# A change to a kernel

A Trainium2 kernel in raw Bass. Each change is traced through the code before it is run; then its result is given, and at the end why.

## The inputs

From the reference program:

~~~python
kernel_name = 'mk_flamingo_gated_d2_seqx_r4_040c79'
~~~

The reference program's inputs, by name, type and shape:

~~~text
x: float32 [2, 1024, 256]
ctx_768: float32 [2, 154, 192]
g_xattn: float32 [2]
g_ffn: float32 [2]
L0_xattn_Wq: float32 [256, 1024]
L0_xattn_Wk: float32 [192, 1024]
L0_xattn_Wv: float32 [192, 1024]
L0_xattn_Wo: float32 [1024, 256]
L0_xattn_bo: float32 [256]
L0_ffn_W1: float32 [8, 256, 1024]
L0_ffn_b1: float32 [8, 1024]
L0_ffn_W2: float32 [8, 512, 256]
L0_ffn_b2: float32 [8, 256]
L0_ffn_Wr: float32 [256, 8]
L0_ffn_br: float32 [8]
L1_xattn_Wq: float32 [256, 1024]
L1_xattn_Wk: float32 [192, 1024]
L1_xattn_Wv: float32 [192, 1024]
L1_xattn_Wout: float32 [1024, 256]
L1_xattn_bout: float32 [256]
L1_ffn_cn_w1: float32 [256, 256]
L1_ffn_cn_b1: float32 [256]
L1_ffn_cn_w2: float32 [256, 128]
L1_ffn_cn_b2: float32 [128]
L1_ffn_cn_w3: float32 [128, 64]
L1_ffn_cn_b3: float32 [64]
L1_ffn_cn_w4: float32 [64, 1]
L1_ffn_cn_b4: float32 [1]
L1_ffn_gc_w1: float32 [256, 128]
L1_ffn_gc_b1: float32 [128]
L1_ffn_gc_w2: float32 [128, 64]
L1_ffn_gc_b2: float32 [64]
L1_ffn_gc_w3: float32 [64, 1]
L1_ffn_gc_b3: float32 [1]
L1_ffn_adaptive_range: float32 [1]
~~~

## The kernel

This version passes the check below. Parts that the changes do not touch are left out, as marked.

~~~python
from contextlib import ExitStack
import numpy as np
import concourse.bass as bass
from concourse import mybir
F32 = mybir.dt.float32
F32R = mybir.dt.float32r
U32 = mybir.dt.uint32
ALU = mybir.AluOpType
ACT = mybir.ActivationFunctionType
AX = mybir.AxisListType
P = 128
EPS = 1e-5
# ... lines 13 to 29 left out
def flamingo(nc, t_in, out):
    B, S, D = t_in["x"].shape
    T = B * S
    NT = T // P
    DK = D // P
    _, NKEY, DC = t_in["ctx_768"].shape
    CK = DC // 2
    KEYS = B * NKEY
    INNER = t_in["L0_xattn_Wq"].shape[1]
    NC = INNER // P
# ... lines 40 to 42 left out
    L0 = Attention(0, 4, NKEY, 32, 64 ** -0.5,
                   [(0, 1, True, 0, 0, 0), (1, 2, True, 0, 0, 0), (2, 3, True, 0, 0, 0), (3, 4, True, 0, 0, 1),
                    (4, 5, True, 0, 1, 1), (5, 7, False, 1, 1, 1), (7, 8, True, 1, 1, 1)])
    L1 = Attention(1, 2, KEYS, 64, 1.5 * 128 ** -0.5,
# ... lines 47 to 49 left out
    PAIR = 2 * P
# ... lines 51 to 55 left out
    with ExitStack() as ctx:
# ... lines 57 to 59 left out
        def sem(name):
            if name not in sems:
                sems[name] = ctx.enter_context(nc.semaphore(name))
            return sems[name]
        banks = ctx.enter_context(nc.psum_tensor("banks", [P, 8, 512], F32))
# ... lines 65 to 78 left out
        ctxT = sb("ctxT", [CK, 2, KEYS])
# ... lines 80 to 82 left out
        before = sb("before", [P, P])
# ... lines 84 to 91 left out
        L1_SIZE = DK * INNER + NC * 3 * P + NC * KEYS + NC * D
        HIGH_AT = W1_SIZE - (L1_SIZE - DK * INNER)
        cw_low, = split_parts(HIGH_AT - DK * 2 * D, cw_low=[P, DK, 2 * D])
        V_high, K_high, Wo_high = split_parts(HIGH_AT, V_high=[P, NC, 3, P], K_high=[P, NC, KEYS], Wo_high=[P, NC, D])
# ... lines 96 to 104 left out
        V0_high1, Wq0_high, xT0_low = split_parts(W2_SIZE, V0_high1=[P, NC, V0_WIDTH], Wq0_high=[P, DK, INNER],
# ... lines 106 to 108 left out
        class Region:
            def __init__(self, name, size):
                self.buffer, self.at = sb(name, [P, size]), 0
            def part(self, n, pattern="p n -> p n", rows=P, dt=F32, **dims):
                view = self.buffer[0:rows, self.at:self.at + n]
# ... lines 114 to 120 left out
        Wq_low, V_low, K_low, Wo_low = split_parts(L1_AT, Wq_low=[P, DK, INNER], V_low=[P, NC, 3, P], K_low=[P, NC, KEYS],
# ... lines 122 to 133 left out
        K0 = reg_a.part(2 * NC * 308, "p (b c n) -> p b c n", b=2, c=NC)
        reg_a.at = V0_AT + NC * V0_WIDTH
        probs = reg_a.part(2 * 640, "p (r n) -> p r n", r=2)
        q0 = reg_a.part(NC * PAIR, "p (c n) -> p c n", c=NC)
# ... lines 138 to 141 left out
        ctx_rem = reg_a.part(4 * P, "p (k b n) -> p k b n", rows=CK, k=2, b=2)
# ... lines 143 to 160 left out
        K1 = reg_a.part(NC * KEYS, "p (c n) -> p c n", c=NC)
# ... lines 162 to 166 left out
        Wk1 = reg_a.part(2 * INNER, "p (k n) -> p k n", rows=CK, k=2)
        reg_a.at = 2 * NC * KEYS
        TURNED = KEYS - 2 * P + KEYS
        Wv1 = reg_a.part(2 * INNER, "p (k n) -> p k n", rows=CK, k=2)
        ctx_shifted = reg_a.part(2 * TURNED, "p (k n) -> p k n", rows=CK, k=2)
        ctx_sum = reg_a.part(2, rows=CK)
        assert reg_a.at <= 2 * NC * KEYS + NC * 3 * P
# ... lines 174 to 186 left out
        Wq0_low, o0T_low = split_parts(4 * INNER, Wq0_low=[P, DK, INNER], o0T_low=[P, NC, PAIR])
        reg_b = Region("region_b", 8704)
        Wk = reg_b.part(2 * INNER, "p (k n) -> p k n", rows=CK, k=2)
        Wv = reg_b.part(2 * INNER, "p (k n) -> p k n", rows=CK, k=2)
        Wq = reg_b.part(DK * INNER, "p (k n) -> p k n", k=DK)
# ... lines 192 to 216 left out
        b1_rows = reg_b.part(P, rows=E * 2 * HK)
        assert reg_b.at <= 8704
        at = [0]
        def late(n, pattern="p n -> p n", rows=P, **dims):
            view = w1_region[0:rows, at[0]:at[0] + n]
# ... lines 222 to 226 left out
        cw3, cw4 = late(64), late(1, rows=64)
        cb1, cb2, cb3, cb4 = late(2), late(1), late(1, rows=64), late(1)
        gw1 = late(DK * 128, "p (k n) -> p k n", k=DK)
        gw2, gw3 = late(64), late(1, rows=64)
        gb1, gb2, gb3 = late(1), late(1, rows=64), late(1)
        reach = late(1)
        gw3_wide = late(P, rows=64)
        mean_sb = late(4, "p (k b) -> p k b", k=DK)
        g1, g2, g3 = late(2), late(2, rows=64), late(2)
# ... lines 236 to 245 left out
        both = late(2 * NT, "p (q t) -> p q t", q=2)
# ... lines 247 to 290 left out
        scores = banks[:, 0:4, :].rearrange("p (r u) n -> p r u n", r=2)
# ... lines 292 to 296 left out
        Wq_parts = ((Wq0_high, Wq0_low), (Wq_high, Wq_low))
# ... lines 298 to 308 left out
        def load_queries(eng, layer):
            src = t_in[f"L{layer}_xattn_Wq"].rearrange("(k p) n -> p k n", p=P)
            eng.dma_start((Wq, Wq1)[layer], src).then_inc(sem("qo_in1" if layer else "wq_in0"), 16)
# ... lines 312 to 317 left out
        def kv_units():
            units = [("k", c, 0) for c in range(NC)]
            units += [(kind, b, half) for b in range(2) for kind in "vr" for half in range(2)]
            return units
        KV0 = len(kv_units())
        def kv_bank(n):
            return banks[:, n % 4] if n < NC else banks[:, 4 + (n - NC) % 3]
        def pe_kv(pe, units):
            pe.wait_ge(sem("wk_in0"), 16)
            for n in units:
                kind, a, half = kv_units()[n]
# ... lines 329 to 331 left out
                if n >= (4 if n < NC else NC + 3):
                    pe.wait_ge(sem("kv_sb"), n - (3 if n < NC else 2))
                    if n < NC:
                        pe.wait_ge(sem("kv_high"), n - 3)
                bank = kv_bank(n)
                for k in range(2):
                    if kind == "k":
                        o, l, r = bank[:, 0:KEYS], Wk[:, k, a * P:(a + 1) * P], ctxT[:, k, :]
                    else:
                        r = Wv[:, k, half * 512:(half + 1) * 512]
                        start = a * NKEY
                        l = ctxT[:, k, start:start + P] if kind == "v" else ctx_rem[:, k, a, :]
                        o = bank
                    mm = pe.matmul(o, l, r, start=(k == 0), stop=(k == 1))
                mm.then_inc(sem("kv_ps"), 1)
# ... lines 347 to 353 stand in the diff
            rows = slice(32 * j, 32 * (j + 1))
            return part[rows, half * 4 + j // 2:half * 4 + 4:2, 192 + j % 2 * 64:192 + j % 2 * 64 + 64]
        def rest_bank(bank, j):
            return bank[32 * j:32 * (j + 1), :].rearrange("p (g h n) -> p g h n", g=2, h=4)[:, :, j, :]
        def dve_kv(dve, L, units):
            for n in units:
                kind, a, half = kv_units()[n]
                bank = kv_bank(n)
                if kind == "k":
                    dve.wait_ge(sem("kv_ps"), n + 1)
                    last = dve.tensor_scalar_mul(head_keys(a, 0), keys_of(bank, 0), L.scale)
                elif kind == "v":
                    high, low = V0[a]
                    dve.wait_ge(sem("kv_high"), n + 1)
                    last = dve.tensor_tensor(whole_values(low, half), bank.rearrange("p (c i n) -> p c i n", c=4, i=2),
                                             whole_values(high, half).bitcast(F32), ALU.subtract)
                else:
                    high, low = V0[a]
                    dve.wait_ge(sem("kv_high"), n + 1)
                    for j in range(4):
                        last = dve.tensor_tensor(rest_values(low, half, j), rest_bank(bank, j),
                                                 rest_values(high, half, j).bitcast(F32), ALU.subtract)
                last.then_inc(sem("kv_sb"), 1)
        def act_kv(act, L, units):
            for n in units:
                kind, a, half = kv_units()[n]
                bank = kv_bank(n)
                act.wait_ge(sem("kv_ps"), n + 1)
                if kind == "k":
                    last = act.activation(head_keys(a, 1), keys_of(bank, 1), ACT.Copy, scale=L.scale)
                elif kind == "v":
                    last = act.copy(whole_values(V0[a][0], half), bank.rearrange("p (c i n) -> p c i n", c=4, i=2))
                else:
                    for j in range(4):
                        last = act.copy(rest_values(V0[a][0], half, j), rest_bank(bank, j))
                last.then_inc(sem("kv_high"), 1)
        KV1_UNITS = [("v", 0, 0), ("v", 0, 1)] + [("k", c, 0) for c in range(NC)] + [("v", 1, 0), ("v", 1, 1)] + \
            [("r", 0, half) for half in range(2)]
# ... lines 392 to 394 left out
        def pe_kv1(pe, units):
            for n in units:
                kind, a, half = KV1_UNITS[n]
# ... lines 398 to 403 left out
                keys = slice(0, KEYS) if a % 2 else slice(TURNED - KEYS, TURNED)
                bank = banks[:, KV1_BANKS[n]]
                for k in range(2):
                    if kind == "k":
                        mm = pe.matmul(bank[:, 0:KEYS], Wk1[:, k, a * P:(a + 1) * P], ctx_shifted[:, k, keys],
                                       start=(k == 0), stop=(k == 1))
                    else:
                        left = ctxT[:, k, a * P:(a + 1) * P] if kind == "v" else ctx_rem1[:, k, :]
                        mm = pe.matmul(bank, left, Wv1[:, k, half * 512:(half + 1) * 512], start=(k == 0), stop=(k == 1))
                mm.then_inc(sem("kv1_ps"), 1)
        def act_kv1(act, units):
            for n in units:
                kind, a, half = KV1_UNITS[n]
                act.wait_ge(sem("kv1_ps"), n + 1)
                bank = banks[:, KV1_BANKS[n]]
                if kind == "k":
                    last = act.activation(K1[:, a, :], bank[:, 0:KEYS], ACT.Copy, scale=L1.scale)
                elif kind == "v":
                    last = act.copy(V1[:, half * 4:half * 4 + 4, a, :], bank.rearrange("p (c n) -> p c n", c=4))
                else:
                    act.wait_ge(sem("v_zero"), 1)
                    for j in range(2):
                        rows = slice(64 * j, 64 * j + 64)
                        last = act.copy(V1[rows, half * 4 + j:half * 4 + 4:2, 2, :],
                                        bank[rows, :].rearrange("p (g j n) -> p g j n", g=2, j=2)[:, :, j, :])
# ... lines 429 to 446 left out
        def pe_pair_q(pe, L, g):
            (W_high, W_low), (x_high, x_low) = Wq_parts[L.index], xT_parts[L.index]
            for u in range(2):
                cols = slice((2 * g + u) * P, (2 * g + u + 1) * P)
                for k in range(DK):
                    mm = pe_split(pe, misc_ps[:, u * PAIR:(u + 1) * PAIR], (W_high[:, k, cols], W_low[:, k, cols]),
                                  (x_high[:, k, :], x_low[:, k, :]), k == 0, k == DK - 1)
            mm.then_inc(sem("q2_ps"), 1)
        def pe_pair_scores(pe, L, n, b):
            g, rows = n // 2, slice(n % 2 * P, (n % 2 + 1) * P)
# ... lines 457 to 463 stand in the diff
            mm.then_inc(sem("s_ps"), 1)
        def pe_pair_probsT(pe, L, n):
            row = normed if L is L0 else probs_row[:, n % 2]
            for m in range(5):
                mm = pe.transpose(probsT_ps[:, m * P:(m + 1) * P], row[:, m * P:(m + 1) * P], ident[:])
            mm.then_inc(sem("pt_ps"), 1)
        def pe_pair_pv(pe, L, g, u, b):
            c = 2 * g + u
            p_high, p_low = pT_parts[L.index]
            for i in range(3):
                if L is L0:
                    m = 2 * u + i if i < 2 else 4
                    cols = slice(64 * i, 64 * i + P) if i < 2 else slice(192, 192 + P)
# ... lines 477 to 484 left out
        def pe_pair_out(pe, L, r, bank, chunks, groups_done):
            (o_high, o_low), (W_high, W_low) = oT_parts[L.index], Wo_parts[L.index]
            rows = slice(r * P, (r + 1) * P)
            for c in chunks:
                if c == NC - 2:
                    pe.wait_ge(sem("o2_sb"), L.groups + groups_done)
                mm = pe_split(pe, bank[:, 0:D], (o_high[:, c, rows], o_low[:, c, rows]), (W_high[:, c, :], W_low[:, c, :]),
# ... lines 492 to 494 left out
        def pe_pairs(pe, L):
            t0, s0, x0, g0 = L.tiles, L.steps, L.pairs, L.groups
            if L is L0:
# ... lines 498 to 500 left out
            if L is L0:
                pe_kv(pe, range(4, NC))
                pe.wait_ge(sem("Wq0_split"), 2)
# ... lines 504 to 507 left out
            if L is L0:
                pe.wait_ge(sem("kv_sb"), NC)
                pe.wait_ge(sem("kv_high"), NC)
            else:
                pe.wait_ge(sem("l1_low"), 2)
            pe.wait_ge(sem("q2_sb"), g0 + 1)
            pe_pair_scores(pe, L, 0, 0)
            pe_pair_q(pe, L, 1)
            if L is L0:
                pe_pair_scores(pe, L, 1, 0)
                pe_kv(pe, range(NC, KV0))
            else:
                pe.wait_ge(sem("l1_low"), 4)
            def emit(i, first, last, before=None, batch=None, after=None):
                group = g0 + 4 * i
                def transposes(n):
                    s = 8 * i + n
                    if not (first and n == 0):
                        pe.wait_ge(sem("p_norm"), s0 + s)
                        if not (first and n == 1):
                            pe.wait_ge(sem("pt2_low"), s0 + s - 1)
                        pe_pair_probsT(pe, L, (n - 1) % 8)
                def next_scores(n):
                    s = 8 * i + n
                    if not (last and n == 7) and not (first and n == 0 and L is L0):
                        if n % 2 == 1:
                            pe.wait_ge(sem("q2_sb"), g0 + 4 * i + (n + 1) // 2 + 1)
                        if not (first and n == 0):
                            pe.wait_ge(sem("p_exp"), s0 + s)
                        pe_pair_scores(pe, L, (n + 1) % 8, after if n == 7 else batch)
                def values(n):
                    s = 8 * i + n
                    if n % 2 == 1 and not (first and n == 1):
                        pe.wait_ge(sem("pt2_low"), s0 + s - 1)
                        if not (first and n == 3):
                            pe.wait_ge(sem("o2_sb"), group + n // 2 - 1)
                        if first and n == 3 and L is L0:
                            pe.wait_ge(sem("kv_sb"), KV0)
                        pe_pair_pv(pe, L, (n // 2 - 1) % 4, 0, before if n < 3 else batch)
                    if n % 2 == 0 and not (first and n in (0, 2)):
                        pe_pair_pv(pe, L, (n // 2 - 2) % 4, 1, before if n < 3 else batch)
                next_scores(0)
                transposes(0)
                pe.wait_ge(sem("q2_sb"), g0 + 4 * i + 2)
                pe_pair_q(pe, L, 2)
                values(0)
                next_scores(1)
                transposes(1)
                pe.wait_ge(sem("q2_sb"), g0 + 4 * i + 3)
                pe_pair_q(pe, L, 3)
                values(1)
                next_scores(2)
                transposes(2)
                if not first:
                    pe.wait_ge(sem("q2_sb"), g0 + 4 * i + 4)
                    if is_body(i, 1):
                        if L is L0:
# ... lines 565 to 606 left out
            pe.wait_ge(sem("p_norm"), s0 + STEPS)
# ... lines 608 to 623 left out
        def stats_of(dve, t, which, slot=None):
            into = stats[:, t, :] if slot is None else loop_stats[:, slot, :]
            dve.bn_stats(into, tile_of(x, t)).then_inc(sem(f"stats_{which}"), 1)
        def aggregate(dve, t, which, count, signal=True, slot=None):
            if count is not None:
                dve.wait_ge(sem(f"stats_{which}"), count)
            into = mean_var[:, t] if slot is None else moments[:, slot]
            a = dve.bn_aggr(into, stats[:, t, :] if slot is None else loop_stats[:, slot, :])
            if signal:
                a.then_inc(sem(f"var_{which}"), 1)
        def pool_rstd(pool, t, n, which, count, slot=None):
            at = slice(t, t + n) if isinstance(t, int) else bass.ds(t, n)
            source = mean_var[:, at] if slot is None else moments[:, slot:slot + 1]
            pool.wait_ge(sem(f"var_{which}"), count)
            pool.tensor_tensor(mean_var[:, at], source, zero_eps[:, :].unsqueeze(1).broadcast_to([P, n, 2]), ALU.add)\
                .then_inc(sem(f"shift_{which}"), 1)
            pool.wait_ge(sem(f"shift_{which}"), count)
            pool.tensor_tensor(rstd[:, at], mean_var[:, at, 1], minus_half[:, 0:n], ALU.pow)\
                .then_inc(sem(f"rstd_{which}"), 1)
# ... lines 643 to 649 left out
        def dve_normalize(dve, t, into):
            dve.tensor_scalar(into[:], tile_of(x, t), column_of(mean_var[:, :, 0], t), column_of(rstd, t),
                              ALU.subtract, ALU.mult).then_inc(sem("xn_ready"), 1)
# ... lines 653 to 660 left out
        def W2_rest(dve, piece, count):
            dve.wait_ge(sem("W2_high"), count)
            dve.tensor_tensor(tile_of(W2_low_part, piece), tile_of(W2, piece), tile_of(W2_high_part, piece).bitcast(F32),
                              ALU.subtract).then_inc(sem("W2_split"), 1)
# ... lines 665 to 670 left out
        def last_stats(dve, L):
# ... lines 672 to 675 left out
            for t in (NT - 2, NT - 1):
                aggregate(dve, t, "out", t0 + t + 1, t == NT - 1)
        def dve_pairs(dve, L):
            t0, s0, x0, g0 = L.tiles, L.steps, L.pairs, L.groups
            o0 = OUT * L.index
            def mixed_pair(t):
# ... lines 682 to 687 left out
                for n in (t, t + 1):
                    aggregate(dve, n, "in", NT + t + 2, n == t + 1)
            def pair_q_rest(count, g):
                part = slice(2 * g, 2 * g + 2)
                dve.wait_ge(sem("q2_high"), count)
                dve.tensor_tensor(q_low[:, part, :], misc_ps.rearrange("p (u n) -> p u n", u=2),
                                  q_high[:, part, :].bitcast(F32), ALU.subtract).then_inc(sem("q2_sb"), 1)
            def pair_x_rest(count):
                high, low = xT_parts[L.index]
                dve.wait_ge(sem("xt2_high"), x0 + count)
                dve.tensor_tensor(low[:], misc_ps.rearrange("p (k n) -> p k n", k=DK),
                                  high[:].bitcast(F32), ALU.subtract).then_inc(sem("xt2_sb"), 1)
            def row_max(n, s):
# ... lines 701 to 707 stand in the diff
                dve.reciprocal(recip[:, n % 2, 0:L.hs], sums[:, n % 2, 0:L.hs]).then_inc(sem("recip_ready"), 1)
            def probsT_rest(n, s):
                high, low = pT_parts[L.index]
                dve.wait_ge(sem("pt2_high"), s0 + s + 1)
                at = slice(n % 2 * P, (n % 2 + 1) * P)
                dve.tensor_tensor(low[:, n // 2 % 2, :, at], probsT_ps[:, 0:640].rearrange("p (m n) -> p m n", m=5),
                                  high[:, n // 2 % 2, :, at].bitcast(F32), ALU.subtract).then_inc(sem("pt2_low"), 1)
            def o_rest(g, group):
                high, low = oT_parts[L.index]
                part = slice(2 * g, 2 * g + 2)
                dve.wait_ge(sem("o2_high"), g0 + group + 1)
                dve.tensor_tensor(low[:, part, :], o_ps.rearrange("p (u n) -> p u n", u=2),
                                  high[:, part, :].bitcast(F32), ALU.subtract).then_inc(sem("o2_sb"), 1)
            def part_low(n):
                raw, high, low, c = L1_PARTS[n]
                dve.wait_ge(sem("l1_high"), n + 1)
                dve.tensor_tensor(low[:, c:c + 4], raw[:, c:c + 4], high[:, c:c + 4].bitcast(F32), ALU.subtract)                    .then_inc(sem("l1_low"), 1)
            def first_layer():
                dve.wait_ge(sem("x_first"), 16)
                for t in range(4):
                    stats_of(dve, t, "in")
                for t in range(4):
                    aggregate(dve, t, "in", 4, t == 3)
# ... lines 731 to 738 stand in the diff
                reciprocals(0, 0)
                row_max(1, 1)
                dve.wait_ge(sem("x_rest"), 16)
                for n in range(NC, KV0):
                    dve_kv(dve, L, (n,))
# ... lines 744 to 752 stand in the diff
                mixed_pair(0)
                part_low(4)
                dve.wait_ge(sem("rstd_in"), 3)
                dve_normalize(dve, 0, xn)
                dve_normalize(dve, 1, xn_odd)
                pair_x_rest(1)
                part_low(5)
                pair_q_rest(1, 0)
                row_max(0, 0)
                mixed_pair(2)
                pair_q_rest(2, 1)
            if L is L0:
# ... lines 765 to 767 left out
            def emit(i, first, last, before=None, batch=None, after=None):
                for n in range(8):
                    s, t, r, g = 8 * i + n, 2 * i + n // 4, n // 4, n % 4
                    mixing = L is L1 and (not isinstance(t, int) or t + 4 < NT)
                    if g == 2 and mixing:
                        dve.wait_ge(sem("mixed"), t + 5)
                    if g == 3 and mixing:
                        dve.wait_ge(sem("stats_in"), NT + 1 + t + 4)
                    if n in (5, 7) and not first:
                        dve.wait_ge(sem("y_done"), t0 + 2 * i + n // 2 - 3)
                    if n == 6 and not first:
# ... lines 779 to 784 stand in the diff
                            row_max((n + 1) % 8, s + 1)
                    if not (first and n == 0):
                        probsT_rest((n - 1) % 8, s - 1)
                    if g < 2 and mixing:
                        mix(dve, t + 4, r, g)
                    if g == 2 and mixing:
                        stats_of(dve, t + 4, "in", slot=2 + r)
                    if g == 3 and mixing:
                        aggregate(dve, t + 4, "in", None, slot=2 + r)
                    if n in (1, 3) and not last:
                        into, m = (xn, 2 * i + 2) if n == 1 else (xn_odds[L.index], 2 * i + 3)
                        dve.wait_ge(sem("xt2_ps"), x0 + i + 1)
                        if L is L1:
                            dve.wait_ge(sem("rstd_in"), 4 if first else m + 1)
                        dve_normalize(dve, m, into)
                    if n in (5, 7) and not first:
                        stats_of(dve, 2 * i + n // 2 - 4, "out", slot=n // 2 - 2)
                    if n == 6 and not first:
                        aggregate(dve, 2 * i - 2, "out", None, slot=0)
                    if n == 0 and not (first or is_body(i, 1)):
                        aggregate(dve, 2 * i - 3, "out", None, slot=1)
                    if n in (2, 4) and L is L1 and not (first or is_body(i, 1)):
                        early = 2 * i - 4 + (n - 2) // 2
                        dve.wait_ge(sem("rstd_out"), OUT + early + 1)
# ... lines 809 to 814 stand in the diff
                        pair_x_rest(i + 2)
                    if n > 5 and not last and L is L1:
                        pair_q_rest(4 * i + n - 1, n - 6)
                    if n % 2 == 0 and not (first and n in (0, 2)):
                        o_rest((n // 2 - 2) % 4, 4 * i + n // 2 - 2)
                    if L is L0 and batch == 1 and not isinstance(i, int) and n in (2, 4, 6):
                        W2_rest(dve, 3 * i + n // 2 - 6, 3 * i + n // 2 - 15)
                    if L is L0 and last and n > 2:
                        W2_rest(dve, n + 2, n + 4)
            pair_bodies(dve, L, emit)
            dve.wait_ge(sem("stats_out"), t0 + NT - 2)
            probsT_rest(7, STEPS - 1)
            o_rest(2, GROUPS - 2)
            aggregate(dve, NT - 3, "out", None, slot=1)
            if L is L0:
# ... lines 830 to 849 left out
        def act_pairs(act, L):
            s0, x0, g0 = L.steps, L.pairs, L.groups
            def x_high(count):
                act.wait_ge(sem("xt2_ps"), x0 + count)
                act.copy(xT_parts[L.index][0][:], misc_ps.rearrange("p (k n) -> p k n", k=DK)).then_inc(sem("xt2_high"), 1)
            def pair_q_high(count, g):
                act.wait_ge(sem("q2_ps"), g0 + count)
                if L is L0:
                    act.copy(q0[:, 2 * g:2 * g + 2, :], misc_ps.rearrange("p (u n) -> p u n", u=2)).then_inc(sem("q2_sb"), 1)
                else:
                    act.copy(q_high[:, 2 * g:2 * g + 2, :], misc_ps.rearrange("p (u n) -> p u n", u=2))\
                        .then_inc(sem("q2_high"), 1)
            def probsT_high(n, s):
                act.wait_ge(sem("pt_ps"), s0 + s + 1)
                at = slice(n % 2 * P, (n % 2 + 1) * P)
                act.copy(pT_parts[L.index][0][:, n // 2 % 2, :, at], probsT_ps[:, 0:640].rearrange("p (m n) -> p m n", m=5))\
                    .then_inc(sem("pt2_high"), 1)
            def o_high(g, group):
                act.wait_ge(sem("o2_ps"), g0 + group + 1)
                act.copy(oT_parts[L.index][0][:, 2 * g:2 * g + 2, :], o_ps.rearrange("p (u n) -> p u n", u=2))\
                    .then_inc(sem("o2_high"), 1)
            def exponentials(n, s):
                act.wait_ge(sem("bias_ready"), s0 + s + 1)
                if L is L0 and not (isinstance(s, int) and s < 2):
                    act.wait_ge(sem("p_norm"), s - 1)
# ... lines 875 to 881 stand in the diff
                                       accum_out=sums[:, n % 2, u:u + 1])
                e.then_inc(sem("p_exp"), 1)
            def W2_high_piece(piece):
                act.copy(tile_of(W2_high_part, piece), tile_of(W2, piece)).then_inc(sem("W2_high"), 1)
# ... lines 886 to 903 stand in the diff
                pair_q_high(1, 0)
                act.wait_ge(sem("pads_zero"), 1)
                exponentials(0, 0)
                pair_q_high(2, 1)
                exponentials(1, 1)
                act.wait_ge(sem("v_pads"), 1)
                act.wait_ge(sem("wo_in0"), 16)
                for n in range(NC, KV0):
                    act_kv(act, L, (n,))
                    if n in (NC + 1, NC + 5):
                        part = slice((n - NC) // 4 * NC // 2, ((n - NC) // 4 + 1) * NC // 2)
                        act.copy(Wo0_high[:, part], Wo[:, part]).then_inc(sem("Wo_high"), 1)
            def second_layer():
                act.wait_ge(sem("ey_ps"), SLOTS)
                for raw, high, low, c in L1_PARTS:
                    act.copy(high[:, c:c + 4], raw[:, c:c + 4]).then_inc(sem("l1_high"), 1)
                x_high(1)
# ... lines 921 to 924 left out
            if L is L0:
# ... lines 926 to 928 left out
            def emit(i, first, last, before=None, batch=None, after=None):
                for n in range(8):
# ... lines 931 to 933 left out
                    if not (last and n == 7) and not (first and n == 0 and L is L0):
# ... lines 935 to 937 left out
                    if n == 5 and not last:
                        x_high(i + 2)
# ... lines 940 to 943 left out
                    if L is L0 and batch == 1 and not isinstance(i, int) and n in (1, 3, 5):
                        act.wait_ge(sem("w2_in"), 16)
                        W2_high_piece(3 * i + n // 2 - 5)
                    if L is L0 and last and 1 < n < 7:
                        W2_high_piece(n + 3)
            pair_bodies(act, L, emit)
            if L is L0:
# ... lines 951 to 981 left out
        def gate_bias(pool, layer):
            pool.wait_ge(sem("bo_in"), 16 * (layer + 1))
            pool.tensor_tensor(gated_bo[:], gated_bo[:], gates[:, layer:layer + 1].broadcast_to([P, D]), ALU.mult)\
                .then_inc(sem("gbo_ready"), 1)
        def pool_first(pool):
            def emit(i, first, last, before, batch, after):
                for n in range(8):
                    s = 8 * i + n
                    pool.wait_ge(sem("recip_ready"), s + 1)
                    if not (first and n == 0):
                        pool.wait_ge(sem("pt_ps"), s)
                    pr = probs[:, n % 2, :].rearrange("p (j n) -> p j n", j=4)
                    rc = recip[:, n % 2, 0:4].unsqueeze(2)
                    pool.tensor_tensor(normed[:, 0:512].rearrange("p (j n) -> p j n", j=4), pr[:, :, 0:P],
                                       rc.broadcast_to([P, 4, P]), ALU.mult)
                    pool.tensor_tensor(normed[:, 512:640].rearrange("p (j n) -> p j n", j=4), pr[:, :, P:160],
                                       rc.broadcast_to([P, 4, 32]), ALU.mult).then_inc(sem("p_norm"), 1)
                    if first:
                        pool.wait_ge(sem("Wo_high"), 2)
# ... lines 1001 to 1006 stand in the diff
                        pool_rstd(pool, 2 * i - 3, 1, "out", 2 * i - 2, slot=1)
# ... lines 1008 to 1020 stand in the diff
            pool_rstd(pool, NT - 2, 2, "out", OUT)
        def pool_pairs(pool):
            t0, s0 = NT, STEPS
            def emit(i, first, last):
                for n in range(8):
                    s, t, r, g = 8 * i + n, 2 * i + n // 4, n // 4, n % 4
                    gathering = not isinstance(t, int) or t + 5 < NT
                    pool.wait_ge(sem("recip_ready"), s0 + s + 1)
                    if g == 1 and gathering:
                        pool.wait_ge(sem("slot_now_ready"), t + 6)
                    rc = recip[:, n % 2, 0:2].unsqueeze(2).broadcast_to([P, 2, 320])
                    pool.tensor_tensor(probs1[:, n % 2], probs1[:, n % 2], rc, ALU.mult).then_inc(sem("p_norm"), 1)
                    if g == 0 and (not isinstance(t, int) or 1 <= t <= NT - 4):
                        pool_rstd(pool, t + 3, 1, "in", t + 4, slot=3 - r)
# ... lines 1035 to 1040 left out
                    if n == 1 and not (first or is_body(i, 1)):
                        pool_rstd(pool, 2 * i - 3, 1, "out", OUT + 2 * i - 2, slot=1)
                    if n == 7 and not first:
                        pool_rstd(pool, 2 * i - 2, 1, "out", OUT + 2 * i - 1, slot=0)
            gate_bias(pool, 1)
            pool_rstd(pool, 2, 2, "in", 4)
            pool.wait_ge(sem("gbo_ready"), 2)
            pair_bodies(pool, L1, emit)
            pool_rstd(pool, NT - 3, 1, "out", OUT + NT - 2, slot=1)
            pool_split(pool)
            pool_rstd(pool, NT - 2, 2, "out", 2 * OUT)
# ... lines 1052 to 1089 left out
        def pool_routing(pool):
            pool.memset(V1[:, :, 2, :], 0.0).then_inc(sem("v_zero"), 1)
            pool.wait_ge(sem("in_tile_ready"), 1)
            for c in range(TOP):
                n = slice(c * NT, (c + 1) * NT)
                pool.tensor_tensor(numbered[:, n], in_tile[:, n], token_id.unsqueeze(2).broadcast_to([P, NT, SLOTS]),
                                   ALU.mult).then_inc(sem("numbered_ready"), 1)
        def dve_routing(dve):
# ... lines 1098 to 1104 left out
            for t in range(NT):
                dve.tensor_scalar(xn_all[:, t, :], x[:, t, :], mean_var[:, t, 0:1], rstd[:, t:t + 1],
                                  ALU.subtract, ALU.mult).then_inc(sem("xe_ready"), 1)
# ... lines 1108 to 1110 left out
            rest = KEYS - 2 * P
            for to, first, keys in ((0, 2 * P, rest), (rest, 0, KEYS)):
                shifted = dve.scalar_tensor_tensor(ctx_shifted[:, :, to:to + keys],
                                                   ctx_sum.unsqueeze(2).broadcast_to([CK, 2, keys]),
                                                   -1.0 / (3 * KEYS), ctxT[:, :, first:first + keys], ALU.mult, ALU.add)
            shifted.then_inc(sem("ctx_shifted"), 1)
            for t0 in range(0, NT, 4):
                at = slice(t0, t0 + 4)
                dve.wait_ge(sem("logit_ps"), t0 + 4)
                link(dve.tensor_tensor(logits[:, at], banks[:, 4 + t0 // 4 % 2, t0 * E:(t0 + 4) * E].rearrange("p (t e) -> p t e", t=4),
                                       br[:, :].unsqueeze(1).broadcast_to([P, 4, E]), ALU.add))
# ... lines 1122 to 1128 left out
                for c in range(TOP):
                    last = dve.tensor_tensor(chosen[:, c, at], iota_e[:].unsqueeze(1).broadcast_to([P, 4, E]),
                                             top_atf[:, at, c].unsqueeze(2).broadcast_to([P, 4, E]), ALU.is_equal)
# ... lines 1132 to 1134 left out
            dve.tensor_tensor(weight[:, 0, :], top[:, :, 1], top[:, :, 0], ALU.subtract).then_inc(sem("margin_ready"), 1)
# ... lines 1136 to 1140 left out
            link(dve.tensor_tensor(tiles_cmp[:], upto[:, NT - 1, :].unsqueeze(2).broadcast_to([P, E, NT]),
                                   iota_t[:].unsqueeze(1).broadcast_to([P, E, NT]), ALU.is_gt))
            link(dve.tensor_reduce(tiles_of[:], tiles_cmp[:], AX.X, ALU.add))
            link(dve.tensor_tensor_scan(tiles_end[:], ones[:, 0:E], tiles_of[:], 0.0, ALU.mult, ALU.add))
            link(dve.tensor_tensor(owner_cmp, iota_s[0:1, :].unsqueeze(2).broadcast_to([1, SLOTS, E]),
                                   tiles_end[0:1, :].unsqueeze(1).broadcast_to([1, SLOTS, E]), ALU.is_ge))
            link(dve.tensor_reduce(owner_f[:], owner_cmp, AX.X, ALU.add))
            dve.tensor_scalar(owner[:], owner_f[:], float(E - 1), None, ALU.min).then_inc(sem("owner_ready"), 1)
            link(dve.tensor_tensor(tiles_base[:], tiles_end[:], tiles_of[:], ALU.subtract))
            link(dve.tensor_tensor(place_i[:], upto[:], totals[:], ALU.subtract))
            link(dve.tensor_tensor(place[:], place_i[:], banks[:, 4, 0:NT * E].rearrange("p (t e) -> p t e", t=NT), ALU.add))
            link(dve.scalar_tensor_tensor(place_i[:], tiles_base[:].unsqueeze(1).broadcast_to([P, NT, E]), float(P),
# ... lines 1153 to 1160 left out
            link(dve.tensor_tensor(slot_part[:, 1], slot_f[:], slot_part[:, 0], ALU.subtract))
            dve.tensor_tensor(in_tile, slot_start.unsqueeze(1).broadcast_to([P, TOP * NT, SLOTS]),
                              start_of.unsqueeze(2).broadcast_to([P, TOP * NT, SLOTS]), ALU.is_equal)\
                .then_inc(sem("in_tile_ready"), 1)
            dve.wait_ge(sem("iota16_ready"), 1)
            for n in range(TOP * NT):
                rows = dve.tensor_scalar(in_row[:, n], iota_row16, row_of[:, n:n + 1], None, ALU.is_equal)
                if n % 8 == 7:
                    rows.then_inc(sem("in_row_ready"), 1)
# ... lines 1170 to 1178 left out
        def act_routing(act):
            act.wait_ge(sem("b1_ps"), 1)
            act.copy(b1, banks[:, 5, 0:E * 2 * HK].rearrange("p (e m) -> p e m", e=E)).then_inc(sem("b1_ready"), 1)
            act_kv1(act, (0, 1))
            for t in range(NT):
# ... lines 1184 to 1186 left out
                act.copy(xeT[:, t % 4], banks[:, t % 4, 0:D].rearrange("p (k n) -> p k n", k=DK)).then_inc(sem("xet_sb"), 1)
# ... lines 1188 to 1238 left out
        def pe_experts(pe):
# ... lines 1240 to 1246 left out
            def hidden(r, i):
                pe.wait_ge(sem(f"w1_in{r}"), 16 * (i + 1))
                for part in range(2):
                    for m in range(HK):
                        cols = slice(part * H + m * P, part * H + (m + 1) * P)
# ... lines 1252 to 1278 left out
        def act_experts(act):
            act.wait_ge(sem("owner_ready"), 1)
            def evacuate_x(j, r):
                act.wait_ge(sem("xgt_ps"), j + 1)
                act.copy(xgT[:, r], misc_ps[:, 0:D].rearrange("p (k n) -> p k n", k=DK)).then_inc(sem("xgt_sb"), 1)
# ... lines 1284 to 1290 left out
            def act_high(j, r, reused):
# ... lines 1292 to 1294 left out
                act.copy(actT_high[:, r], act_sum).then_inc(sem("act_high"), 1)
            def query_high(n):
                act.copy(Wq_high_parts[:, n], Wq1_parts[:, n]).then_inc(sem("query_high"), 1)
# ... lines 1298 to 1314 left out
        def dve_experts(dve):
# ... lines 1316 to 1329 left out
            def act_low(j, r):
                dve.wait_ge(sem("act_high"), j + 1)
                dve.tensor_tensor(actT_low[:, r], act_sum, actT_high[:, r].bitcast(F32), ALU.subtract)\
# ... lines 1333 to 1348 left out
        def pool_experts(pool):
# ... lines 1350 to 1364 left out
            def emit(i):
                for j, r in body_tiles(i):
# ... lines 1367 to 1375 left out
                    if query_part(j) is not None:
                        n = query_part(j)
                        pool.wait_ge(sem("query_high"), n + 1)
                        pool.tensor_tensor(Wq_low_parts[:, n], Wq1_parts[:, n], Wq_high_parts[:, n].bitcast(F32),
                                           ALU.subtract).then_inc(sem("query_low"), 1)
# ... lines 1381 to 1415 left out
        def is_body(i, n):
            return isinstance(i, int) and i == n
# ... lines 1418 to 1436 left out
        def pe_uv(pe, j, t):
# ... lines 1438 to 1444 left out
            rows = slice(t * P, (t + 1) * P)
            for k in range(DK):
                mm = pe_split(pe, banks[:, uv_bank(j, t), :], (curT_high[:, j, k, rows], curT_low[:, j, k, rows]),
# ... lines 1448 to 1516 left out
        def act_turn(act, j):
            act.wait_ge(sem("turn_ps"), j + 1)
            act.copy(curT_high[:, j], banks[:, 2 * j:2 * j + 2, :]).then_inc(sem("turn_high"), 1)
        def act_coupling(act):
            act.wait_ge(sem("coupling_in"), 16 * LOADS)
            def uv(j, t):
                n = 4 * j + t
                act.wait_ge(sem("uv_ps"), n + 1)
                act.copy(U[:, n, :], banks[:, uv_bank(j, t), 0:D]).then_inc(sem("u_sb"), 1)
# ... lines 1526 to 1541 left out
            def global_layer(n):
                dst, rows, bias = ((g1, P, gb1), (g2, 64, gb2), (g3, P, half_gb3))[n]
                src = banks[0:rows, 3, 2 * n:2 * n + 2]
# ... lines 1545 to 1572 left out
        def first_cur(dve, t):
            dve.tensor_scalar(tile_of(cur, t), tile_of(x, t), column_of(mean_var[:, :, 0], t), column_of(rstd, t),
                              ALU.subtract, ALU.mult).then_inc(sem("cur_first"), 1)
        def turned_low(dve, j):
            dve.wait_ge(sem("turn_high"), j + 1)
            dve.tensor_tensor(curT_low[:, j], banks[:, 2 * j:2 * j + 2, :], curT_high[:, j].bitcast(F32), ALU.subtract)\
# ... lines 1579 to 1582 left out
        def halves(dve):
# ... lines 1584 to 1589 left out
            dve.tensor_copy(gw3_wide, gw3.broadcast_to([64, P])).then_inc(sem("gw3_wide_ready"), 1)
        def dve_coupling(dve):
# ... lines 1592 to 1619 left out
            def coefficients(j, c):
                b = j // (NB // B)
                tiles = slice(4 * j, 4 * j + 4)
# ... lines 1623 to 1658 left out
            def last_factors(j):
                coefficients(j, CYCLES - 1)
                tiles = slice(4 * j, 4 * j + 4)
                dve.tensor_tensor(last_part[:, tiles, :], turned_gains[:, tiles, :],
                                  c_up[:, CYCLES - 1, tiles].unsqueeze(2).broadcast_to([P, 4, 2]), ALU.mult)\
# ... lines 1664 to 1707 left out
        def pool_split(pool):
# ... lines 1709 to 1711 left out
            pool.tensor_tensor(cw_low[:, :, 0:D], cw1, cw_high[:, :, 0:D].bitcast(F32), ALU.subtract)\
                .then_inc(sem("cw_split"), 1)
            pool.wait_ge(sem("cw_split"), 2)
            for part in (cw_high, cw_low):
                for k in range(DK):
                    t = pool.tensor_tensor(part[:, k, D:2 * D], part[:, 1 - k, 0:D].bitcast(F32),
                                           signs[:, 4 + k:5 + k].broadcast_to([P, D]), ALU.mult)
            t.then_inc(sem("cw_split"), 1)
        def pool_coupling(pool):
            pool.wait_ge(sem("o2_ps"), 2 * GROUPS)
            for j in range(NB):
                tiles = slice(4 * j, 4 * j + 4)
                pool.wait_ge(sem("cur_first"), 4 * j + 4)
                for h in range(2):
                    src = slice(128, 256) if h == 0 else slice(0, 128)
                    half = pool.tensor_tensor(
                        turned_x[:, tiles, h * 128:(h + 1) * 128].rearrange("p t (s n) -> p t s n", s=2),
                        cur[:, tiles, src].rearrange("p t (s n) -> p t s n", s=2),
                        signs[:, 2 * h:2 * h + 2].unsqueeze(1).broadcast_to([P, 4, 2]).unsqueeze(3)
                        .broadcast_to([P, 4, 2, 64]), ALU.mult)
                half.then_inc(sem("x_turned"), 1)
        @block.sync
        def _(sp):
# ... lines 1735 to 1737 left out
            sp.dma_start(ctx_rows[0:KEYS - 256, 2], c2[256:KEYS]).then_inc(sem("ctx_in"), 16)
# ... lines 1739 to 1772 left out
        def _(pool):
# ... lines 1774 to 1805 left out
            for t in range(5):
                if t == 2:
                    pool_rstd(pool, 0, 2, "in", 3)
# ... lines 1809 to 1816 left out
        def _(act):
            act_pairs(act, L0)
# ... lines 1819 to 1823 left out
        def _(dve):
            dve.wait_ge(sem("ctxT_ps"), 1)
            dve.tensor_copy(ctxT[:, :, :], banks[0:CK, 0:2, 0:KEYS]).then_inc(sem("ctxT_ready"), 1)
            dve.wait_ge(sem("ctxT_ready"), 1)
            dve.wait_ge(sem("rem_zero"), 1)
            for j in range(4):
                for k in range(2):
                    last = dve.tensor_copy(ctx_rem[:, k, :, j * 32:j * 32 + NKEY - P],
                                           ctxT[:, k, :].rearrange("p (b n) -> p b n", b=2)[:, :, P:NKEY])
            last.then_inc(sem("rem_ready"), 1)
            for j in range(2):
                last = dve.tensor_copy(ctx_rem1[:, :, j * 76:j * 76 + KEYS - 256], ctxT[:, :, 256:KEYS])
            last.then_inc(sem("rem_ready"), 1)
            dve_pairs(dve, L0)
# ... lines 1838 to 1844 left out
        def _(pe):
            pe.wait_ge(sem("ctx_in"), 32)
            pe.wait_ge(sem("ident_ready"), 1)
            for k in range(2):
                for r in range(3):
                    n = P if r < 2 else KEYS - 256
# ... lines 1851 to 1854 left out
            pe_pairs(pe, L0)
# ... lines 1856 to 1859 left out
_INS = ["x", "ctx_768", "g_xattn", "g_ffn"] + [f"L0_xattn_{n}" for n in ("Wq", "Wk", "Wv", "Wo", "bo")] \
    + [f"L0_ffn_{n}" for n in ("W1", "b1", "W2", "b2", "Wr", "br")] \
    + [f"L1_xattn_{n}" for n in ("Wq", "Wk", "Wv", "Wout", "bout")] \
# ... lines 1863 to 1878 left out
~~~

## The check

Each version is built for the chip and then run in the instruction-level simulator with its race detector on. The run must end, and the outputs must be finite and agree with the reference within bounds. A version can fail by a data race, a semaphore race, a deadlock, NaN or inf, wrong values, a read of memory that it has not written, or a refusal by the build. The simulator fills memory that was never written with NaN and refuses most reads of bytes that still belong to an earlier tile. The race detector takes semaphore waits and drains, with what follows from them, as order. Queue order serves between TensorE's matmuls and transposes, except in the row-tile case below; on another engine it does not order a compute instruction's write after an earlier compute instruction's read, whatever the distance. It also counts as data races, when nothing orders them, two engines on one PSUM bank and 32-partition quadrant, reads included; two matmuls from different row tiles of one tiling mode into one bank and quadrant; and two Pool instructions in which different Q7 cores both read or both write the same 16 partitions, the cores being counted from each operand's start partition. A wait on an engine's compute instruction covers its earlier compute instructions. Most reads of SBUF or PSUM bytes last written under another tensor's name are refused, padding included.

## Change 1, to the kernel above

~~~diff
--- before.py
+++ after.py
@@ -347,7 +347,7 @@
         def keys_of(bank, i):
             return bank[64 * i:64 * i + 64, 0:KEYS].rearrange("p (b n) -> p b n", b=2)
         def head_keys(c, i):
-            return K0[64 * i:64 * i + 64, :, c, i * NKEY:(i + 1) * NKEY]
+            return K0[64 * i:64 * i + 64, :, c, 0:NKEY]
         def whole_values(part, half):
             return part[:, half * 4:half * 4 + 4, 0:256].rearrange("p c (i n) -> p c i n", n=P)[:, :, :, 0:64]
         def rest_values(part, half, j):
@@ -457,7 +457,10 @@
             for u in range(2):
                 c, o = 2 * g + u, scores[:, n % 2, u, 0:KEYS]
                 if L is L0:
-                    mm = pe.matmul(o, q0[:, c, rows], K0[:, b, c, :], start=True, stop=True)
+                    for i in range(2):
+                        half = slice(64 * i, 64 * i + 64)
+                        mm = pe.matmul(scores[:, n % 2, i, u * NKEY:(u + 1) * NKEY], q0[half, c, rows], K0[half, b, c, 0:NKEY],
+                                       start=True, stop=True)
                 else:
                     mm = pe_split(pe, o, (q_high[:, c, rows], q_low[:, c, rows]), (K_high[:, c, :], K_low[:, c, :]),
                                   True, True)
@@ -701,7 +704,7 @@
                 dve.wait_ge(sem("s_ps"), s0 + s + 1)
                 into, source = negmax[:, n % 2, 0:L.hs], scores[:, n % 2, :, 0:KEYS]
                 if L is L0:
-                    into, source = into.rearrange("p (u i) -> p u i", u=2), source.rearrange("p u (i n) -> p u i n", i=2)
+                    into, source = into.rearrange("p (u i) -> p i u", u=2), source.rearrange("p i (u n) -> p i u n", u=2)
                 dve.tensor_reduce(into, source, AX.X, ALU.max, negate=True).then_inc(sem("bias_ready"), 1)
             def reciprocals(n, s):
                 dve.wait_ge(sem("p_exp"), s0 + s + 1)
@@ -731,8 +734,10 @@
                 dve.wait_ge(sem("rstd_in"), 1)
                 dve_normalize(dve, 0, xn)
                 dve_normalize(dve, 1, xn_odd0)
-                dve.wait_ge(sem("k_zero"), 1)
                 dve_kv(dve, L, range(4))
+                dve.wait_ge(sem("Wq0_high"), 2)
+                dve.tensor_tensor(Wq0_low[:, 1], Wq[:, 1], Wq0_high[:, 1].bitcast(F32), ALU.subtract)\
+                    .then_inc(sem("Wq0_split"), 1)
                 pair_x_rest(1)
                 dve_kv(dve, L, range(4, NC))
                 row_max(0, 0)
@@ -744,9 +749,6 @@
                     if n >= NC + 2:
                         for t in range(2 * (n - NC), 2 * (n - NC) + 2):
                             stats_of(dve, t, "in")
-                for t in range(4, NT):
-                    aggregate(dve, t, "in", NT, t == NT - 1)
-                dve.wait_ge(sem("rstd_in"), 2)
             def second_layer():
                 for n in range(4):
                     part_low(n)
@@ -779,6 +781,8 @@
                         dve.wait_ge(sem("stats_out"), t0 + 2 * i - 1)
                     if n == 0 and not (first or is_body(i, 1)):
                         dve.wait_ge(sem("stats_out"), t0 + 2 * i - 2)
+                    if L is L0 and is_body(i, 1) and n == 1:
+                        dve.wait_ge(sem("rstd_in"), 2)
                     if not (first and n == 0 and L is L0):
                         reciprocals(n, s)
                         if not (last and n == 7):
@@ -809,6 +813,9 @@
                         first_cur(dve, early)
                     if n < 2 and L is L1:
                         pair_q_rest(4 * i + n + 3, n + 2)
+                    if first and L is L0 and n in (1, 2, 3):
+                        for m in range(4 * n, 4 * n + 4):
+                            aggregate(dve, m, "in", NT, m == NT - 1)
                     if n in (3, 5) and not first:
                         add_y(dve, L, 2 * i + n // 2 - 3, n // 2 - 1, misc_ps[:, 0:D])
                     if n == 5 and not last:
@@ -875,7 +882,7 @@
                 for u in range(L.hs):
                     if L is L0:
                         into = probs[:, n % 2, 160 * u:160 * u + NKEY]
-                        source = scores[:, n % 2, u // 2, u % 2 * NKEY:(u % 2 + 1) * NKEY]
+                        source = scores[:, n % 2, u % 2, u // 2 * NKEY:(u // 2 + 1) * NKEY]
                     else:
                         into, source = probs1[:, n % 2, u, 12 * u:12 * u + KEYS], scores[:, n % 2, u, 0:KEYS]
                     e = act.activation(into, source, ACT.Exp, bias=negmax[:, n % 2, u:u + 1],
@@ -886,18 +893,17 @@
             def first_layer():
                 act.wait_ge(sem("eps_ready"), 1)
                 zero = zero_eps[:, 0:1]
-                act.copy(K0.rearrange("p b c n -> p (b c n)"), zero.broadcast_to([P, 2 * NC * KEYS])).then_inc(sem("k_zero"), 1)
                 for high, low in V0:
                     for part in (high, low):
                         act.copy(part[:, :, 64:128], zero.unsqueeze(2).broadcast_to([P, NC, 64]))
                         z = act.copy(part[:, :, 192:320], zero.unsqueeze(2).broadcast_to([P, NC, P]))
                 z.then_inc(sem("v_pads"), 1)
-                act.wait_ge(sem("k_zero"), 1)
-                act_kv(act, L, range(4))
-                x_high(1)
+                act_kv(act, L, range(2))
                 act.wait_ge(sem("wq_in0"), 16)
                 for k in range(DK):
                     act.copy(Wq0_high[:, k], Wq[:, k]).then_inc(sem("Wq0_high"), 1)
+                    act_kv(act, L, (2 + k,))
+                x_high(1)
                 act_kv(act, L, range(4, NC))
                 act.wait_ge(sem("gates_in"), 32)
                 act.activation(gates[:], gates[:], ACT.Tanh).then_inc(sem("gates_ready"), 1)
@@ -1001,6 +1007,8 @@
                         pool.wait_ge(sem("kv_ps"), KV0)
                         pool.tensor_tensor(Wo0_low[:, n], Wo[:, n], Wo0_high[:, n].bitcast(F32), ALU.subtract)\
                             .then_inc(sem("Wo_split"), 1)
+                    if first and n == 5:
+                        pool_rstd(pool, 4, NT - 4, "in", 2)
                     if n in (5, 7):
                         x_and_bias(pool, 0, 2 * i + n // 2 - 2, n // 2 - 2, None if first else 2 * i + n // 2 - 3)
                     if n == 1 and not (first or is_body(i, 1)):
@@ -1008,13 +1016,11 @@
                     if n == 7 and not first:
                         pool_rstd(pool, 2 * i - 2, 1, "out", 2 * i - 1, slot=0)
             pool_rstd(pool, 0, 4, "in", 1)
-            for k in range(DK):
-                pool.wait_ge(sem("Wq0_high"), k + 1)
-                pool.tensor_tensor(Wq0_low[:, k], Wq[:, k], Wq0_high[:, k].bitcast(F32), ALU.subtract)\
-                    .then_inc(sem("Wq0_split"), 1)
+            pool.wait_ge(sem("Wq0_high"), 1)
+            pool.tensor_tensor(Wq0_low[:, 0], Wq[:, 0], Wq0_high[:, 0].bitcast(F32), ALU.subtract)\
+                .then_inc(sem("Wq0_split"), 1)
             pool.wait_ge(sem("gates_ready"), 1)
             gate_bias(pool, 0)
-            pool_rstd(pool, 4, NT - 4, "in", 2)
             pool.wait_ge(sem("gbo_ready"), 1)
             pair_bodies(pool, L0, emit)
             pool_rstd(pool, NT - 3, 1, "out", NT - 2, slot=1)
~~~

### Trace

1. The diff in order.
   - `head_keys`: both head halves of K0 now use columns 0:NKEY.
   - `pe_pair_scores`, L0: two 64-row matmuls per chunk. The bank is indexed by head half i, the columns by chunk u.
   - `row_max`: permuted output and input views of `negmax` and `scores`.
   - DVE `first_layer`: the `k_zero` wait goes; `Wq0_low[:, 1]` is now made here, incrementing `Wq0_split`.
   - The DVE aggregates of tiles 4.. and the `rstd_in` ≥ 2 wait leave `first_layer`. The wait lands at body 1, n == 1. The aggregates land at first body, n = 1, 2, 3.
   - `exponentials`: the source indices are swapped.
   - ACT `first_layer`: the K0 zeroing goes; the order of key copies, `Wq0_high` and `x_high` changes.
   - Pool: `pool_rstd(4, NT - 4, "in", 2)` moves to the first body, n == 5; Pool keeps only `Wq0_low[:, 0]`.

2. Sizes. `K0 = reg_a.part(2 * NC * 308, ...)` and the zeroing over `2 * NC * KEYS` give KEYS = 308, so NKEY = 154. `KV0` is NC + 8. The stats loop runs n - NC = 2..7, giving t = 4..15, so NT = 16 if it completes the tiles. Value units with halves of 512 give INNER = 1024 and NC = 8; `split_parts(4*INNER)` holds Wq0_low at 2*1024 and o0T_low at 8*256, which sum to 4096. Those two parts are disjoint.

3. Do K0's written bytes cover the new reads? For i=0, DVE writes `K0[0:64, :, c, 0:154]`. For i=1, ACT writes `K0[64:128, :, c, 0:154]`. PE reads `K0[half, b, c, 0:NKEY]`, exactly those. Columns 154..307 are not written now, but no printed L0 line reads them. K1 views the same region but is filled in full by `act.activation(K1[:, a, :], ...)` before use. PE's scores sit behind `kv_sb` ≥ NC and `kv_high` ≥ NC. No NaN source here.

4. Is the pair of 64-row matmuls safe in PSUM? `scores` is `banks[:, 0:4]` as (r u). Step n=0 uses bank 0 for i=0 and bank 1 for i=1; n=1 uses banks 2 and 3. The inner loop issues (u=0,i=0) to bank 0, (u=0,i=1) to bank 1, (u=1,i=0) to bank 0 columns 154..307, (u=1,i=1) to bank 1 columns 154..307. Row tile 0 therefore only meets even banks and row tile 64 only odd ones. The Trainium skill's PSUM page says different row tiles may not access one bank together; here they never share one. Step n=2 returns to bank 0 with the same tile.

5. Does `start=True` at u=1 harm u=0? On that page `first_mm` clears bits over the whole bank, not data. The u=0 product is already a finished group by then, and nothing accumulates onto it afterwards. Output 154 columns ending at 308 stays within 512. Operands `q0[half, c, rows]` and `K0[half, b, c, 0:NKEY]` start on the same partition, 0 or 64, both F32 by `part`'s default. The operands are legal in place and size.

6. Completion: `mm.then_inc(sem("s_ps"), 1)` sits on the last, row tile 64. Does it cover row tile 0? The stated check lets a wait on an engine's compute instruction cover its earlier compute instructions, and the TensorE page says matmuls complete in program order across tiles. Covered.

7. Reuse of score banks: step n+1 waits `p_exp` ≥ s0+s, meaning exponentials of step s-1 finished; for n=1 (s=1), scores(2) into banks 0,1 needs exp(0). ACT had waited for `bias_ready`, so the DVE maximum is ordered as well. The key copies had used banks 0..3 through n=7; the two waits for NC precede scores(0).

8. Values: head h = 2u + i. Scores lie at [bank i, columns u*154]. ACT with its loop variable h reads `u % 2` = i and `u // 2` = chunk: h=0→(0,0), h=1→(1,0), h=2→(0,1), h=3→(1,1). `row_max` writes through "p (u i) -> p i u", so source (i,u) lands at 2u+i. Bias column h matches. Probabilities keep their old places, so the value products are unaffected. Zero padding contributed nothing before, so the sums are the same.

9. Key copy order on ACT: units 0,1, `Wq0_high` 0, unit 2, `Wq0_high` 1, unit 3, `x_high(1)`, units 4..7. `kv_high` climbs 1..8 in unit order. PE unit 4 wants `kv_high` ≥ 1 and `kv_sb` ≥ 1; unit 7 wants 4 and 4. Can the new wait of DVE on `Wq0_high` ≥ 2 close a cycle? ACT before that point needs `wq_in0` and `kv_ps` up to 3. DVE has already normalized x and copied four units. `x_high` needs `xt2_ps`, fed from `xn_ready` given earlier. The PE prologue lines 498 to 500 and 504 to 507 are left out; nothing printed makes PE need `Wq0_split` before units 0..3. No cycle in sight.

10. `Wq0_split` now has two incrementing engines. The printed wait is `pe.wait_ge(sem("Wq0_split"), 2)`, and there are exactly two increments, one Pool and one DVE. A value of 2 requires both, so no wait can be met by the wrong one. DVE reads `Wq[:, 1]` behind ACT's `wq_in0` wait followed by `Wq0_high` = 2. The written slices [:,0] and [:,1] are disjoint.

11. Removed `k_zero` waits: ACT's V0 pads are still guarded by `act.wait_ge(sem("v_pads"), 1)` before value copies, and DVE's value writes follow `kv_high`. K0 has no earlier zero writer left to race with.

12. Aggregates: n=1 gives m=4..7, n=2 gives 8..11, n=3 gives 12..15, with `var_in` raised to 2 at m=15. Each waits `stats_in` ≥ 16, already issued in `first_layer`, ordering the same-engine read. Loop output statistics use `loop_stats` slots, so `stats` is not overwritten.

13. Pool at first body n=5 waits `var_in` ≥ 2. Does DVE at n=3 need Pool past n=5? From other engines it needs only early `p_exp`, `s_ps`, `pt2_high` and `xt2_ps` events, and through them Pool's early `p_norm`. Pool's n=5 itself already needs `recip_ready` = 6, which comes after DVE's n=3. It proceeds, sets `shift_in` = 2 and `rstd_in` = 2. The `var_in` wait also covers the unsignalled aggregates 4..14.

14. First readers of tiles 4..15: body 0 normalizes m=2 at n=1 and m=3 at n=3, both from the first four statistics. Body 1 normalizes m=4 at n=1, after `wait_ge(rstd_in, 2)` at the top of that same step. Body 1, n=3 and later bodies follow on the same engine. Is body 1 emitted with an integer i? `pair_bodies` is left out, but `is_body(i, 1)` already steers startup, for instance in PE's `if is_body(i, 1)`. The Pool write of `mean_var[:, 4:16]` is disjoint from DVE's reads of columns 2 and 3.

15. Did the lost early DVE wait on `rstd_in` ≥ 2 guard anything else? It had ordered DVE after `gate_bias`; DVE touches no `gated_bo` in printed lines. Pool's `x_and_bias` first runs at n=5 on tile 0, after `recip_ready`, which follows DVE's statistics and normalization of that tile. Pool's `Wo0_low` writes keep the `kv_ps` ≥ KV0 and `Wo_high` waits.

16. Weighing: no fault was followed to the end. The riskiest new access is the pair of 64-row score matmuls; `scores[:, n % 2, i, ...]` gives each row tile its own bank and closes it. Second is the late `rstd`, closed by the wait at body 1, n == 1. Remaining doubt lies in the hidden prologue and `pair_bodies`. The forecast is a pass.

Verdict before the run: it passes the check (chance of passing: 84 in 100).

### Result

The version failed with a data race.

~~~text
PsumBankConflict: PSUM bank conflict (core 0): PE WRITE(banks) and the earlier Activation READ(banks) both use PSUM bank 4, partitions 0-31, and nothing orders them: the earlier instruction is Activation instruction #45 and engine PE is only synchronized with Activation instructions through #42.
Prior Instruction I-1520 : ACT TensorCopy wait:S[kv_ps]>=15 out=[dt.float32r@V0_high1_set+192:[[2560, 32], [640, 2], [1, 64]]] in=[dt.float32@banks_set+2048:[[4096, 32], [256, 2], [1, 64]]] 
Current Instruction I-6412 :  PE Matmult wait:S[p_norm]>=1 out=[dt.float32@banks_set+2048:[[4096, 128], [1, 128]]] in=[dt.float32@ident_set:[[128, 128], [1, 128]], dt.float32@region_a_set+17984:[[19008, 128], [1, 128]]] start_tensor_calc=True stop_tensor_calc=True is_transpose=True tile_size=(128, 128) tile_position=(0, 0) 
~~~

## Trying a fix

PE's first probability transpose, waiting only for `p_norm` ≥ 1, writes bank 4 while Activation may still read it. The Activation copy waits `kv_ps` ≥ 15: unit 14, kind `r`, in bank 4 + 6 % 3 = 4. PE's unit 15 waited for `kv_sb` ≥ 13, so PE knows Activation through unit 12, #42; unit 13, a `Wo0_high` copy and unit 14's first copy make #43 to #45. Formerly Pool's `pool_rstd(pool, 4, NT - 4, "in", 2)` stood before its bodies and waited for a `var_in` that DVE raised after every value unit, so `p_norm` carried that order. Moving aggregates and rstd dropped it. PE must wait for `kv_sb` ≥ KV0 before this transpose, which also covers DVE and bank 5; `values` waits only at n == 3. A wait here keeps the late statistics.

~~~diff
--- before.py
+++ after.py
@@ -530,4 +530,6 @@
                         if not (first and n == 1):
                             pe.wait_ge(sem("pt2_low"), s0 + s - 1)
+                        elif L is L0:
+                            pe.wait_ge(sem("kv_sb"), KV0)
                         pe_pair_probsT(pe, L, (n - 1) % 8)
                 def next_scores(n):
~~~

DVE raises `kv_sb` to KV0 only after waiting for each unit's `kv_high`, so the new wait puts both engines' reads of banks 4 and 5 before the transpose. No cycle appears: PE has issued every value unit and `pe_pair_scores(pe, L, 1, 0)`, and neither `act_kv` nor `dve_kv` needs a transpose. The remaining risk is another order that the early `rstd_in` wait supplied to a left-out line; the printed ones hold. Chance of passing: 85 in 100.

The patched version passed the check.

The run confirms that waiting for `kv_sb` ≥ KV0 before L0's first transpose cures the race; it was not run on a chip. The forecast's "waiting for each unit's `kv_high`" is false of key units, for which DVE waits for `kv_ps`; it holds for the value units, which decide here. The overlap of that transpose with value copies is given up, as before the change. The same wait in `values` at n == 3 is now redundant.

## Why change 1 failed

The check counts two engines on one PSUM bank and quadrant, with nothing to order them, as a data race. The Trainium skill's PSUM page says that a TensorE write overlapping a ScalarE read there raises `PSUM_COLLISION`, and that the reader mostly gets wrong data. An early transpose would also overwrite unit 14's product. A chip is exposed; not run.

The trace in hindsight. Step 15 went wrong. It asked what the lost DVE wait guarded and answered only for `gated_bo`, `x_and_bias` and the `Wo0_low` writes, never for the PSUM banks of the value units. The other half of that move, Pool's `pool_rstd(pool, 4, NT - 4, "in", 2)` leaving the lines before `pair_bodies`, was examined in steps 13 and 14 only for deadlock and for the accesses to `mean_var` and `rstd`. That its `var_in` wait might order something else was not asked.

The printed code gave the means to ask. In `transposes`, `pe.wait_ge(sem("p_norm"), s0 + s)` was the sole guard at n == 1, and the next printed `kv_sb` ≥ KV0 stood at n == 3 in `values`. Walking `p_norm` = 1 back through `recip_ready` reaches `reciprocals(0, 0)`, ahead of the value units' evacuation. Only the bank of `probsT_ps` is left out; its 640 columns, the `scores` in banks 0 to 3 and the value units in 4 to 6 made the overlap a question to raise.

Step 16 consequently ranked the score matmuls as riskiest. Steps 4 and 5 on those hold, and the patched version passed with them unchanged.

To carry over. When a wait is moved later on one engine, trace each semaphore that engine signals between the old and new places, and check which accesses on other engines, the reuse of PSUM banks included, relied on the order it carried indirectly.
